# A change to a kernel

A Trainium2 kernel in Tile for eight cores. Each change is traced through the code before it is run; then its result is given, and at the end why.

## The inputs

From the reference program:

~~~python
kernel_name = 'mk_prb_d1_jaxref_r8_7c9216'
~~~

The reference program's inputs, by name, type and shape, before any split over the cores:

~~~text
L0_attn_x: bfloat16 [1, 2048, 256]
L0_attn_Wqkv: bfloat16 [768, 256]
L0_attn_Wout: bfloat16 [256, 256]
L0_ffn_gate_w: bfloat16 [32, 256]
L0_ffn_w11: bfloat16 [32, 128, 256]
L0_ffn_w33: bfloat16 [32, 128, 256]
L0_ffn_w22: bfloat16 [32, 256, 128]
L0_ffn_sw1: bfloat16 [256, 256]
L0_ffn_sw2: bfloat16 [256, 256]
L0_ffn_sw3: bfloat16 [256, 256]
~~~

## The kernel

This version passes the check below. Lines that stand in the diff are not repeated here, as marked.

~~~python
import ml_dtypes
import numpy as np
import concourse.bass as bass
from concourse import mybir
G8 = [list(range(8))]
BF = mybir.dt.bfloat16
F32 = mybir.dt.float32
ALU = mybir.AluOpType
ACTF = mybir.ActivationFunctionType
SH = ("core_a", "core_b", "hbm")
def input_shard_spec():
    return {
        "L0_attn_x": (None, SH, None),
        "L0_attn_Wout": (None, SH),
        "L0_ffn_w11": (SH, None, None),
        "L0_ffn_w33": (SH, None, None),
        "L0_ffn_w22": (SH, None, None),
        "L0_ffn_sw1": (SH, None),
        "L0_ffn_sw3": (SH, None),
        "L0_ffn_sw2": (None, SH),
    }
def _tables():
    inv = 1.0 / 10000.0 ** (np.arange(0, 16, 2, dtype=np.float32) / 16)
    pos = np.arange(2048, dtype=np.float32)
# ... lines 25 to 73 stand in the diff
            nc.sync.dma_start(
# ... lines 75 to 100 stand in the diff
        for n in range(2):
# ... lines 102 to 107 stand in the diff
                nc.tensor.transpose(tp[:, k, n * 128 : n * 128 + 128], xn[:, n, k * 128 : k * 128 + 128], ident)
        xnT_own = sb.tile([128, 2, 256], BF, name="xnT_own")
        nc.vector.tensor_copy(xnT_own[:], tp[:])
        xnT = sb.tile([128, 8, 2, 256], BF, name="xnT")
# ... lines 112 to 158 stand in the diff
                nc.tensor.matmul(lg[:, n, :], xT_own[:, k, n * 128 : n * 128 + 128], waT[:, k, 64:96], start=k == 0, stop=k == 1)
        for k in range(2):
# ... lines 161 to 168 stand in the diff
        for n in range(2):
# ... lines 170 to 178 stand in the diff
        m6 = sb.tile([128, 2, 8], F32, name="m6")
        wsel = sb.tile([128, 2, 32], F32, name="wsel")
        wsum = sb.tile([128, 2], F32, name="wsum")
        wrec = sb.tile([128, 2], F32, name="wrec")
# ... lines 183 to 188 stand in the diff
            z[:].rearrange("p n (g e) -> p (n g) e", e=4),
            pen[:].rearrange("p n g -> p (n g)").unsqueeze(2).to_broadcast([128, 16, 4]),
            ALU.add,
# ... lines 192 to 203 stand in the diff
        cT_own = sb.tile([32, 256], BF, name="cT_own")
        nc.vector.tensor_copy(cT_own[:], tpw[:])
        with tc.collective(replica_groups=G8, shared_outs=[cT_all[:, :]], sems=1) as cc:
# ... lines 207 to 274 stand in the diff
                    nc.tensor.matmul(ps[32 * j : 32 * j + 32, :], waT[:, k, c0 : c0 + 32], xch(j, k), start=k == 0, stop=k == 1)
        th = wk.tile([128, 512], BF, name="th", tag="th")
        nc.scalar.activation(th[:], gs[:], ACTF.Tanh, scale=0.5)
        a1 = wk.tile([128, 512], BF, name="a1", tag="a1")
        nc.vector.scalar_tensor_tensor(a1[:], th[:], 1.0, gs[:], ALU.add, ALU.mult)
        hs = sb.tile([128, 512], BF, name="hs")
# ... lines 281 to 302 stand in the diff
            for s, kt in enumerate(kts):
                c0 = 128 * max(0, kt - 4 * j)
                S = psS.tile([128, 2, 512], F32, name="S", tag="S")
                tiles.append((kt, c0, S))
# ... lines 307 to 319 stand in the diff
            return tiles
        def expo(j, tiles):
            res = []
            for kt, c0, S in tiles:
                P = pp.tile([128, 2, 512], BF, name="P", tag="P")
                nc.scalar.activation(P[:, :, c0:512], S[:, :, c0:512], ACTF.Exp, scale=0.25)
                if kt >= 4 * j:
                    nc.gpsimd.affine_select(
                        P[:, :, c0 : c0 + 128],
                        P[:, :, c0 : c0 + 128],
                        pattern=[[0, 2], [1, 128]],
                        compare_op=ALU.is_ge,
                        fill=0.0,
                        base=0,
                        channel_multiplier=-1,
                    )
                res.append((kt, P))
            return res
        def pv(j, ps, acc):
            for kt, P in ps:
                for qt in range(max(0, kt - 4 * j), 4):
                    for h in range(2):
# ... lines 342 to 348 stand in the diff
                        )
        def norm(j, acc):
            rec = wk.tile([128, 4, 2], F32, name="rec", tag="rec", bufs=2)
            nc.vector.reciprocal(rec[:], acc[:, :, :, 16])
            on = wk.tile([128, 4, 2, 16], BF, name="on", tag="on", bufs=2)
            nc.vector.tensor_tensor(
                on[:].rearrange("p a h d -> p (a h) d"),
                acc[:, :, :, 0:16].rearrange("p a h d -> p (a h) d"),
                rec[:].rearrange("p a h -> p (a h)").unsqueeze(2).to_broadcast([128, 8, 16]),
                ALU.mult,
# ... lines 359 to 390 stand in the diff
            fin = sb.tile([128, 1024], BF, name=f"fin{j}")
            with tc.collective(replica_groups=G8, shared_outs=[red[:], fin[:]], shared_ins=[part[:]], sems=2) as cc:
# ... lines 393 to 445 stand in the diff
~~~

## The check

Each version is built for the chip and then run in the instruction-level simulator with its race detector on. The run must end, and the outputs must be finite and agree with the reference within bounds. A version can fail by a data race, a semaphore race, a deadlock, NaN or inf, wrong values, a read of memory that it has not written, or a refusal by the build. The simulator fills memory that was never written with NaN and refuses most reads of bytes that still belong to an earlier tile. Tile gives a tile its slot at its first write; tiles of one tag take their slots in the order in which the code first writes them, while other ready work may be reordered; a deadlock over slots is found when the kernel is built. The race detector takes semaphore waits and drains, with what follows from them, as order. Queue order serves between TensorE's matmuls and transposes, except in the row-tile case below; on another engine it does not order a compute instruction's write after an earlier compute instruction's read, whatever the distance. It also counts as data races, when nothing orders them, two engines on one PSUM bank and 32-partition quadrant, reads included; two matmuls from different row tiles of one tiling mode into one bank and quadrant; and two Pool instructions in which different Q7 cores both read or both write the same 16 partitions, the cores being counted from each operand's start partition. A wait on an engine's compute instruction covers its earlier compute instructions. Most reads of SBUF or PSUM bytes last written under another tensor's name are refused, padding included.

## Change 1, to the kernel above

~~~diff
--- before.py
+++ after.py
@@ -25,49 +25,63 @@
     ang = np.outer(pos, inv)
     ang = np.concatenate([ang, ang], axis=-1)
     cos, sin = np.cos(ang).T, np.sin(ang).T
-    c = np.zeros((128, 1024), np.float32)
-    s = np.zeros((128, 1024), np.float32)
-    for half in range(2):
+    c = np.zeros((128, 512), np.float32)
+    s = np.zeros((128, 512), np.float32)
+    sel = np.zeros((128, 8), np.float32)
+    for j in range(4):
         for h in range(2):
-            r = half * 64 + h * 32
-            c[r : r + 16] = cos[:, half * 1024 : half * 1024 + 1024]
-            s[r : r + 16] = sin[:, half * 1024 : half * 1024 + 1024]
-    sel = np.zeros((128, 64), np.float32)
-    for par in range(2):
+            r = j * 32 + h * 16
+            c[r : r + 16] = cos[:, j * 512 : j * 512 + 512]
+            s[r : r + 16] = sin[:, j * 512 : j * 512 + 512]
+            sel[r : r + 16, 2 * j + h] = 1.0
+    ident = np.eye(128, dtype=np.float32)
+    b = ml_dtypes.bfloat16
+    place = np.zeros((128, 4, 2, 2, 32), np.float32)
+    for j in range(4):
         for h in range(2):
             for d in range(16):
-                p = par * 64 + h * 32 + d
-                sel[p, h * 16 + d] = 1.0
-                sel[p + 16, 32 + h * 16 + d] = 1.0
-    ident = np.eye(128, dtype=np.float32)
-    b = ml_dtypes.bfloat16
-    small = np.concatenate([ident, sel], axis=1).astype(b)
+                place[32 * j + 16 * h + d, j, :, h, d] = 1.0
+    kb = np.zeros((4, 32), np.float32)
+    kb[:, 16:] = 1.0
+    small = np.concatenate([ident, sel, kb.reshape(128, 1)], axis=1).astype(b)
+    place = place.reshape(128, 512).astype(b)
     rope = np.concatenate([c, s], axis=1).astype(b)
-    return small, rope
+    return small, rope, place
+SAFE_NORM2 = 240.0
 def kernel(tc, ins, outs):
     nc = tc.nc
     x, out = ins["L0_attn_x"], outs[0]
-    small_np, rope_np = _tables()
+    small_np, rope_np, place_np = _tables()
     small_d = nc.inline_tensor(small_np, name="small_tab")
+    place_d = nc.inline_tensor(place_np, name="place_tab")
     rope_d = nc.inline_tensor(rope_np, name="rope_tab")
     cT_all = nc.dram_tensor("cT_all", [4, 2048], BF)
     from contextlib import ExitStack
+    ET = mybir.EngineType
     with ExitStack() as es:
         sb = es.enter_context(tc.sbuf_pool(name="sb", bufs=1))
         wk = es.enter_context(tc.sbuf_pool(name="wk", bufs=4))
         pp = es.enter_context(tc.sbuf_pool(name="pp", bufs=6))
         psS = es.enter_context(tc.psum_pool(name="psS", bufs=2))
         psA = es.enter_context(tc.psum_pool(name="psA", bufs=1))
-        psG = es.enter_context(tc.psum_pool(name="psG", bufs=3))
+        psG = es.enter_context(tc.psum_pool(name="psG", bufs=1))
+        es.enter_context(tc.manual_schedule(engines={ET.PE, ET.Activation, ET.DVE, ET.Pool, ET.SP}))
         x_own = sb.tile([128, 2, 256], BF, name="x_own")
         nc.sync.dma_start(out=x_own[:], in_=x[0].rearrange("(n p) d -> p n d", p=128))
-        small = sb.tile([128, 192], BF, name="small")
+        small = sb.tile([128, 137], BF, name="small")
         nc.scalar.dma_start(out=small[:], in_=small_d[:, :])
         ident = small[:, 0:128]
+        sel8 = small[:, 128:136]
         wa = sb.tile([96, 256], BF, name="wa")
+        nc.scalar.dma_start(out=wa[64:96], in_=ins["L0_ffn_gate_w"][:, :])
         nc.scalar.dma_start(out=wa[0:32], in_=ins["L0_ffn_sw1"][:, :])
         nc.scalar.dma_start(out=wa[32:64], in_=ins["L0_ffn_sw3"][:, :])
-        nc.scalar.dma_start(out=wa[64:96], in_=ins["L0_ffn_gate_w"][:, :])
+        w11 = sb.tile([128, 4, 256], BF, name="w11")
+        w33 = sb.tile([128, 4, 256], BF, name="w33")
+        w22 = sb.tile([128, 4, 2, 128], BF, name="w22")
+        nc.scalar.dma_start(out=w11[:], in_=ins["L0_ffn_w11"].rearrange("e i d -> i e d"))
+        nc.scalar.dma_start(out=w33[:], in_=ins["L0_ffn_w33"].rearrange("e i d -> i e d"))
+        nc.scalar.dma_start(out=w22[:], in_=ins["L0_ffn_w22"].rearrange("e (p two) i -> p e two i", two=2))
         wb = sb.tile([96, 256], BF, name="wb")
         pid = nc.sync.partition_id()
         for i in range(3):
@@ -75,26 +89,36 @@
                 out=wb[32 * i : 32 * i + 32],
                 in_=ins["L0_attn_Wqkv"][bass.ds(pid * 32 + 256 * i, 32), :],
             )
+        rope = sb.tile([128, 2, 512], BF, name="rope")
+        nc.sync.dma_start(out=rope[:], in_=rope_d[:, :].rearrange("p (a f) -> p a f", a=2))
+        place = sb.tile([128, 4, 128], BF, name="place")
+        nc.sync.dma_start(out=place[:], in_=place_d[:, :].rearrange("p (j m) -> p j m", j=4))
         wc = sb.tile([128, 2, 64], BF, name="wc")
         nc.sync.dma_start(out=wc[:, :, 0:32], in_=ins["L0_attn_Wout"].rearrange("(k p) e -> p k e", p=128))
         nc.sync.dma_start(out=wc[:, :, 32:64], in_=ins["L0_ffn_sw2"].rearrange("(k p) e -> p k e", p=128))
-        w11 = sb.tile([128, 4, 256], BF, name="w11")
-        w33 = sb.tile([128, 4, 256], BF, name="w33")
-        nc.sync.dma_start(out=w11[:], in_=ins["L0_ffn_w11"].rearrange("e i d -> i e d"))
-        nc.sync.dma_start(out=w33[:], in_=ins["L0_ffn_w33"].rearrange("e i d -> i e d"))
         mhalf = sb.tile([128, 2], F32, name="mhalf")
         nc.gpsimd.memset(mhalf[:], -0.5)
+        stack = sb.tile([128, 2048], BF, name="stack")
+        Wst = sb.tile([128, 256], BF, name="Wst")
+        nc.gpsimd.memset(stack[64:128], 0.0)
         ones = sb.tile([128, 128], BF, name="ones")
         nc.vector.memset(ones[:], 1.0)
-        WQ = sb.tile([128, 2, 2, 2, 64], BF, name="WQ")
-        nc.vector.memset(WQ[:], 0.0)
+        Vaug = sb.tile([128, 16, 2, 17], BF, name="Vaug")
+        nc.vector.memset(Vaug[:, :, :, 16:17], 1.0)
+        KR = sb.tile([128, 2048], BF, name="KR")
+        QR = sb.tile([128, 2048], BF, name="QR")
         st = sb.tile([128, 2, nc.vector.BN_STATS_DIM], F32, name="st")
         mv = sb.tile([128, 2, 2], F32, name="mv")
         for n in range(2):
             nc.vector.bn_stats(out=st[:, n, :], in_=x_own[:, n, :])
+        for n in range(2):
             nc.vector.bn_aggr(out=mv[:, n, :], in_=st[:, n, :])
         veps = sb.tile([128, 2], F32, name="veps")
         nc.vector.tensor_scalar(veps[:], mv[:, :, 1], 1e-5, None, ALU.add)
+        negm = sb.tile([128, 2], F32, name="negm")
+        nc.vector.tensor_scalar(negm[:], mv[:, :, 0], -1.0, None, ALU.mult)
+        kbias = sb.tile([128, 1], F32, name="kbias")
+        nc.vector.tensor_copy(kbias[:], small[:, 136:137])
         rstd = sb.tile([128, 2], F32, name="rstd")
         nc.gpsimd.tensor_tensor(rstd[:], veps[:], mhalf[:], ALU.pow)
         xn = sb.tile([128, 2, 256], BF, name="xn")
@@ -102,6 +126,12 @@
             nc.vector.tensor_scalar(
                 xn[:, n, :], x_own[:, n, :], mv[:, n, 0:1], rstd[:, n : n + 1], ALU.subtract, ALU.mult
             )
+        tpr = psA.tile([128, 2, 256], BF, name="tpr", tag="A")
+        for k in range(2):
+            for n in range(2):
+                nc.tensor.transpose(tpr[:, k, n * 128 : n * 128 + 128], x_own[:, n, k * 128 : k * 128 + 128], ident)
+        xT_own = sb.tile([128, 2, 256], BF, name="xT_own")
+        nc.scalar.copy(xT_own[:], tpr[:])
         tp = psS.tile([128, 2, 256], BF, name="tpx", tag="S")
         for k in range(2):
             for n in range(2):
@@ -112,47 +142,13 @@
         x_all = sb.tile([128, 8, 2, 256], BF, name="x_all")
         with tc.collective(replica_groups=G8, shared_outs=[xnT[:]], sems=1) as cc:
             inc = cc.remote_dma_broadcast_einops(xnT[:], xnT_own[:], remote_sem=cc.sems[0], repeat="R p k t -> S p R k t")
-            ag = cc.last_trigger
             cc.wait_inc(cc.sems[0], inc, acquire=[xnT[:]])
-        rope = sb.tile([128, 2, 1024], BF, name="rope")
-        w22 = sb.tile([128, 4, 2, 128], BF, name="w22")
-        Vaug = sb.tile([128, 16, 2, 32], BF, name="Vaug")
-        stack = sb.tile([128, 2048], BF, name="stack")
-        Wst = sb.tile([128, 256], BF, name="Wst")
-        with tc.issue_after(ag.ins):
-            nc.gpsimd.dma_start(out=rope[:], in_=rope_d[:, :].rearrange("p (a f) -> p a f", a=2))
-            nc.gpsimd.dma_start(out=w22[:], in_=ins["L0_ffn_w22"].rearrange("e (k p) i -> p e k i", p=128))
-            nc.gpsimd.memset(Vaug[:], 1.0)
-            nc.gpsimd.memset(Wst[64:128], 0.0)
-            nc.gpsimd.memset(stack[64:128], 0.0)
-        tpa = psG.tile([128, 2, 96], BF, name="tpa", tag="G")
-        tpb = psG.tile([128, 2, 96], BF, name="tpb", tag="G")
+        nc.gpsimd.memset(Wst[64:128], 0.0)
+        tpa = psG.tile([128, 2, 96], BF, name="tpa", tag="g")
         for k in range(2):
             nc.tensor.transpose(tpa[:, k, :], wa[:, k * 128 : k * 128 + 128], small[0:96, 0:96])
         waT = sb.tile([128, 2, 96], BF, name="waT")
         nc.scalar.copy(waT[:], tpa[:])
-        for k in range(2):
-            nc.tensor.transpose(tpb[:, k, :], wb[:, k * 128 : k * 128 + 128], small[0:96, 0:96])
-        for k in range(2):
-            src = tpb[:, k, 0:64].rearrange("p (a d) -> p a d", d=16)
-            nc.vector.tensor_copy(WQ[:, k, 0].rearrange("p a (h d) -> p (a h) d", d=32)[:, :, 0:16], src)
-            rot = WQ[:, k, 1].rearrange("p a (h d two) -> p (a h) d two", d=16, two=2)
-            srp = tpb[:, k, 0:64].rearrange("p (a d two) -> p a d two", d=8, two=2)
-            nc.vector.tensor_scalar(rot[:, :, 0:8, 0], srp[:, :, :, 1], -1.0, None, ALU.mult)
-            nc.vector.tensor_copy(rot[:, :, 0:8, 1], srp[:, :, :, 0])
-        WvT = sb.tile([128, 2, 32], BF, name="WvT")
-        nc.vector.tensor_copy(WvT[:], tpb[:, :, 64:96])
-        tpc = psG.tile([64, 256], BF, name="tpc", tag="G")
-        for k in range(2):
-            nc.tensor.transpose(tpc[:, k * 128 : k * 128 + 128], wc[:, k, :], ident)
-        nc.scalar.copy(Wst[0:32], tpc[0:32])
-        nc.scalar.mul(Wst[32:64], tpc[32:64], 0.5)
-        tpr = psA.tile([128, 2, 256], BF, name="tpr", tag="A")
-        for k in range(2):
-            for n in range(2):
-                nc.tensor.transpose(tpr[:, k, n * 128 : n * 128 + 128], x_own[:, n, k * 128 : k * 128 + 128], ident)
-        xT_own = sb.tile([128, 2, 256], BF, name="xT_own")
-        nc.scalar.copy(xT_own[:], tpr[:])
         lg = psA.tile([128, 3, 32], F32, name="lg", tag="A")
         for n in range(2):
             for k in range(2):
@@ -161,8 +157,6 @@
             nc.tensor.matmul(lg[:, 2, :], ones[:], waT[:, k, 64:96], start=k == 0, stop=k == 1)
         gsum = sb.tile([128, 32], F32, name="gsum")
         nc.vector.tensor_copy(gsum[:], lg[:, 2, :])
-        negm = sb.tile([128, 2], F32, name="negm")
-        nc.vector.tensor_scalar(negm[:], mv[:, :, 0], -1.0, None, ALU.mult)
         z = sb.tile([128, 2, 32], F32, name="z")
         for n in range(2):
             nc.vector.scalar_tensor_tensor(z[:, n, :], gsum[:], negm[:, n : n + 1], lg[:, n, :], ALU.mult, ALU.add)
@@ -170,9 +164,13 @@
             nc.vector.tensor_scalar(z[:, n, :], z[:, n, :], rstd[:, n : n + 1], None, ALU.mult)
         sg = sb.tile([128, 2, 32], F32, name="sg")
         nc.scalar.activation(sg[:], z[:], ACTF.Tanh, scale=0.5)
-        nc.vector.tensor_scalar(sg[:], sg[:], 0.5, 0.5, ALU.mult, ALU.add)
         gm = sb.tile([128, 2, 8], F32, name="gm")
         nc.vector.tensor_reduce(gm[:], z[:].rearrange("p n (g e) -> p n g e", e=4), mybir.AxisListType.X, ALU.max)
+        tpb = psG.tile([128, 2, 96], BF, name="tpb", tag="u")
+        for k in range(2):
+            nc.tensor.transpose(tpb[:, k, :], wb[:, k * 128 : k * 128 + 128], small[0:96, 0:96])
+        wbT = sb.tile([128, 2, 96], BF, name="wbT")
+        nc.scalar.copy(wbT[:], tpb[:])
         m8 = sb.tile([128, 2, 8], F32, name="m8")
         pen = sb.tile([128, 2, 8], F32, name="pen")
         zm = sb.tile([128, 2, 32], F32, name="zm")
@@ -183,6 +181,7 @@
         cw = sb.tile([128, 2, 32], BF, name="cw")
         for n in range(2):
             nc.vector.max(out=m8[:, n, :], in_=gm[:, n, :])
+        for n in range(2):
             nc.vector.tensor_scalar(pen[:, n, :], gm[:, n, :], m8[:, n, 3:4], -1e30, ALU.is_lt, ALU.mult)
         nc.vector.tensor_tensor(
             zm[:].rearrange("p n (g e) -> p (n g) e", e=4),
@@ -192,12 +191,38 @@
         )
         for n in range(2):
             nc.vector.max(out=m6[:, n, :], in_=zm[:, n, :])
+        nc.vector.tensor_scalar(sg[:], sg[:], 0.5, 0.5, ALU.mult, ALU.add)
+        for n in range(2):
             nc.vector.scalar_tensor_tensor(
                 wsel[:, n, :], zm[:, n, :], m6[:, n, 5:6], sg[:, n, :], ALU.is_ge, ALU.mult, accum_out=wsum[:, n : n + 1]
             )
         nc.vector.reciprocal(wrec[:], wsum[:])
         for n in range(2):
             nc.vector.tensor_scalar(cw[:, n, :], wsel[:, n, :], wrec[:, n : n + 1], 1.25, ALU.mult, ALU.mult)
+        WR = sb.tile([128, 2, 64], BF, name="WR")
+        rot = WR[:].rearrange("p k (a two) -> p k a two", two=2)
+        srp = wbT[:, :, 0:64].rearrange("p k (a two) -> p k a two", two=2)
+        nc.vector.tensor_scalar(rot[:, :, :, 0], srp[:, :, :, 1], -1.0, None, ALU.mult)
+        nc.vector.tensor_copy(rot[:, :, :, 1], srp[:, :, :, 0])
+        w11T = sb.tile([128, 4, 2, 128], BF, name="w11T")
+        w33T = sb.tile([128, 4, 2, 128], BF, name="w33T")
+        w22T = sb.tile([128, 4, 256], BF, name="w22T")
+        for w, wt, eng in ((w11, w11T, nc.vector.tensor_copy), (w33, w33T, nc.scalar.copy)):
+            t8 = psS.tile([128, 4, 2, 128], BF, name="t8", tag="S")
+            for e in range(4):
+                for k in range(2):
+                    nc.tensor.transpose(t8[:, e, k, :], w[:, e, k * 128 : k * 128 + 128], ident)
+            eng(wt[:], t8[:])
+        t8 = psG.tile([128, 4, 2, 128], BF, name="t8", tag="y")
+        for e in range(4):
+            for k in range(2):
+                nc.tensor.transpose(t8[:, e, k, :], w22[:, e, k, :], ident)
+        nc.scalar.copy(w22T[:].rearrange("p e (d k) -> p e k d", k=2), t8[:])
+        tpc = psG.tile([64, 256], BF, name="tpc", tag="g")
+        for k in range(2):
+            nc.tensor.transpose(tpc[:, k * 128 : k * 128 + 128], wc[:, k, :], ident)
+        nc.scalar.copy(Wst[0:32], tpc[0:32])
+        nc.scalar.mul(Wst[32:64], tpc[32:64], 0.5)
         tpw = psA.tile([32, 256], BF, name="tpw", tag="A")
         for n in range(2):
             nc.tensor.transpose(tpw[:, n * 128 : n * 128 + 128], cw[:, n, :], ident)
@@ -207,68 +232,71 @@
             inc = cc.remote_dma_broadcast_einops(cT_all[:, :], cT_own[:], remote_sem=cc.sems[0], rearrange="R (S e) t -> S e (R t)")
             cc.wait_inc(cc.sems[0], inc, acquire=[cT_all[:, :]])
         cbc = sb.tile([128, 4, 2048], BF, name="cbc")
-        for j in range(4):
+        def load_cbc(j):
             nc.sync.dma_start(
                 out=cbc[:, :, 512 * j : 512 * j + 512],
                 in_=cT_all[:, 512 * j : 512 * j + 512].unsqueeze(0).to_broadcast([128, 4, 512]),
             )
-        w11T = sb.tile([128, 4, 2, 128], BF, name="w11T")
-        w33T = sb.tile([128, 4, 2, 128], BF, name="w33T")
-        w22T = sb.tile([128, 4, 256], BF, name="w22T")
-        for wi, (w, wt, eng) in enumerate(((w11, w11T, nc.vector.tensor_copy), (w33, w33T, nc.scalar.copy))):
-            t8 = psS.tile([128, 4, 2, 128], BF, name="t8", tag="S")
-            for e in range(4):
-                for k in range(2):
-                    nc.tensor.transpose(t8[:, e, k, :], w[:, e, k * 128 : k * 128 + 128], ident)
-            eng(wt[:], t8[:])
-        t8 = psS.tile([128, 4, 2, 128], BF, name="t8", tag="S")
-        for e in range(4):
-            for k in range(2):
-                nc.tensor.transpose(t8[:, e, k, :], w22[:, e, k, :], ident)
-        nc.scalar.copy(w22T[:].rearrange("p e (k d) -> p e k d", k=2), t8[:])
         def xch(j, k):
             return xnT[:, 2 * j : 2 * j + 2, k, :]
-        QT = sb.tile([128, 1024], BF, name="QT")
-        KT = sb.tile([128, 1024], BF, name="KT")
-        for a, dst in ((1, KT), (0, QT)):
-            pl = psS.tile([128, 2, 512], F32, name="pl", tag="S")
+        K4 = sb.tile([128, 512], BF, name="K4")
+        Q4 = sb.tile([128, 512], BF, name="Q4")
+        for a, dst in ((1, K4), (0, Q4)):
             pr = psS.tile([128, 2, 512], F32, name="pr", tag="S")
-            for r, ps in ((0, pl), (1, pr)):
-                for jj in range(2):
-                    for k in range(2):
-                        for half in range(2):
-                            nc.tensor.matmul(
-                                ps[half * 64 : half * 64 + 64, jj, :],
-                                WQ[:, k, r, a, :],
-                                xch(2 * half + jj, k),
-                                start=k == 0,
-                                stop=k == 1,
-                            )
-            t1 = wk.tile([128, 1024], BF, name="t1", tag="rt", bufs=2)
-            t2 = wk.tile([128, 1024], BF, name="t2", tag="rt2", bufs=2)
-            nc.vector.tensor_tensor(t1[:], pl[:].rearrange("p a f -> p (a f)"), rope[:, 0, :], ALU.mult)
-            nc.vector.tensor_tensor(t2[:], pr[:].rearrange("p a f -> p (a f)"), rope[:, 1, :], ALU.mult)
+            for r, W in ((0, wbT), (1, WR)):
+                for k in range(2):
+                    for j in range(4):
+                        nc.tensor.matmul(
+                            pr[32 * j : 32 * j + 32, r, :],
+                            W[:, k, 32 * a : 32 * a + 32],
+                            xch(j, k),
+                            start=k == 0,
+                            stop=k == 1,
+                        )
+            t1 = wk.tile([128, 512], BF, name="t1", tag="rt", bufs=2)
+            t2 = wk.tile([128, 512], BF, name="t2", tag="rt2", bufs=2)
+            nc.vector.tensor_tensor(t1[:], pr[:, 0, :], rope[:, 0, :], ALU.mult)
+            nc.vector.tensor_tensor(t2[:], pr[:, 1, :], rope[:, 1, :], ALU.mult)
             nc.vector.tensor_tensor(dst[:], t1[:], t2[:], ALU.add)
-        QX = sb.tile([128, 1024], BF, name="QX")
-        KX = sb.tile([128, 1024], BF, name="KX")
-        for src, dst in ((KT, KX), (QT, QX)):
-            nc.sync.dma_start(out=dst[64:128], in_=src[0:64])
-            nc.sync.dma_start(out=dst[0:64], in_=src[64:128])
         vps = psA.tile([128, 16, 32], F32, name="vps", tag="A")
         for kt in range(16):
             for k in range(2):
                 nc.tensor.matmul(
                     vps[:, kt, :],
                     xnT[:, kt // 2, k, (kt % 2) * 128 : (kt % 2) * 128 + 128],
-                    WvT[:, k, :],
+                    wbT[:, k, 64:96],
                     start=k == 0,
                     stop=k == 1,
                 )
-        nc.vector.tensor_copy(
-            Vaug[:, :, :, 0:16], vps[:].rearrange("p t (h d) -> p t h d", h=2)
-        )
-        gs = psG.tile([128, 512], F32, name="gs", tag="G")
-        us = psG.tile([128, 512], F32, name="us", tag="G")
+        load_cbc(0)
+        for t, dst in ((K4, KR), (Q4, QR)):
+            for jj in range(2):
+                pl = psS.tile([128, 2, 512], F32, name="pl", tag="S")
+                for i in range(2):
+                    nc.tensor.matmul(pl[:, i, :], place[:, 2 * jj + i, :], t[:], start=True, stop=True)
+                o = dst[:, 1024 * jj : 1024 * jj + 1024]
+                i_ = pl[:].rearrange("p a f -> p (a f)")
+                if t is K4:
+                    nc.scalar.activation(o, i_, ACTF.Identity, bias=kbias[:])
+                else:
+                    nc.scalar.copy(o, i_)
+        nps = psG.tile([128, 2, 4, 8], F32, name="nps", tag="y")
+        for i, t in enumerate((K4, Q4)):
+            sq = wk.tile([128, 512], BF, name="sq", tag="sq", bufs=2)
+            nc.vector.tensor_tensor(sq[:], t[:], t[:], ALU.mult)
+            for c in range(4):
+                nc.tensor.matmul(nps[:, i, c, :], sq[:, 128 * c : 128 * c + 128], sel8, start=True, stop=True)
+        nmax = sb.tile([128, 1], BF, name="nmax")
+        nc.vector.tensor_reduce(nmax[:], nps[:].rearrange("p a c e -> p (a c e)"), mybir.AxisListType.X, ALU.max)
+        ntp = psG.tile([1, 128], BF, name="ntp", tag="y")
+        nc.tensor.transpose(ntp[:], nmax[:], ident)
+        nm1 = sb.tile([1, 1], F32, name="nm1")
+        nc.vector.tensor_reduce(nm1[:], ntp[:], mybir.AxisListType.X, ALU.max)
+        flag = sb.tile([1, 1], mybir.dt.int32, name="flag")
+        nc.vector.tensor_scalar(flag[:], nm1[:], SAFE_NORM2, None, ALU.is_gt)
+        nc.vector.tensor_copy(Vaug[:, :, :, 0:16], vps[:].rearrange("p t (h d) -> p t h d", h=2))
+        gs = psG.tile([128, 512], F32, name="gs", tag="g")
+        us = psG.tile([128, 512], F32, name="us", tag="u")
         for ps, c0 in ((gs, 0), (us, 32)):
             for k in range(2):
                 for j in range(4):
@@ -281,22 +309,34 @@
         nc.vector.tensor_tensor(hs[:], a1[:], us[:], ALU.mult)
         for j in range(4):
             nc.sync.dma_start(out=stack[32:64, 512 * j : 512 * j + 512], in_=hs[32 * j : 32 * j + 32, :])
+        for j in range(1, 4):
+            load_cbc(j)
         H = sb.tile([128, 4, 2048], BF, name="H")
-        groups = [(j, [2 * i, 2 * i + 1]) for j in range(4) for i in range(2 * j + 2)]
-        def moe(j, e):
-            sl = slice(512 * j, 512 * j + 512)
-            g = psG.tile([128, 512], F32, name="g", tag="G")
-            u = psG.tile([128, 512], F32, name="u", tag="G")
+        def gu(m):
+            j, e = m // 4, m % 4
+            g = psG.tile([128, 512], F32, name="g", tag="g")
+            u = psG.tile([128, 512], F32, name="u", tag="u")
             for k in range(2):
                 nc.tensor.matmul(g[:], w11T[:, e, k, :], xch(j, k), start=k == 0, stop=k == 1)
             for k in range(2):
                 nc.tensor.matmul(u[:], w33T[:, e, k, :], xch(j, k), start=k == 0, stop=k == 1)
+            return m, g, u
+        def tanh(un):
+            m, g, u = un
             th = wk.tile([128, 512], BF, name="th", tag="th")
             nc.scalar.activation(th[:], g[:], ACTF.Tanh, scale=0.5)
+            return m, g, u, th
+        def gate(un):
+            m, g, u, th = un
             a1 = wk.tile([128, 512], BF, name="a1", tag="a1")
             nc.vector.scalar_tensor_tensor(a1[:], th[:], 1.0, g[:], ALU.add, ALU.mult)
             a2 = wk.tile([128, 512], BF, name="a2", tag="a2")
             nc.vector.tensor_tensor(a2[:], a1[:], u[:], ALU.mult)
+            return m, a2
+        def hmul(un):
+            m, a2 = un
+            j, e = m // 4, m % 4
+            sl = slice(512 * j, 512 * j + 512)
             nc.gpsimd.tensor_tensor(H[:, e, sl], a2[:], cbc[:, e, sl], ALU.mult)
         def qk(j, kts):
             tiles = []
@@ -307,13 +347,10 @@
             for h in range(2):
                 for s, (kt, c0, S) in enumerate(tiles):
                     b = s * 64 + h * 32
-                    K = KT if kt // 8 == s else KX
-                    Q = QT if j // 2 == s else QX
-                    q0 = (j % 2) * 512
                     nc.tensor.matmul(
                         S[:, h, c0:512],
-                        K[b : b + 16, (kt % 8) * 128 : (kt % 8) * 128 + 128],
-                        Q[b : b + 16, q0 + c0 : q0 + 512],
+                        KR[b : b + 32, kt * 128 : kt * 128 + 128],
+                        QR[b : b + 32, 512 * j + c0 : 512 * j + 512],
                         start=True,
                         stop=True,
                     )
@@ -342,7 +379,7 @@
                         nc.tensor.matmul(
                             acc[:, qt, h, 0:17],
                             P[:, h, qt * 128 : qt * 128 + 128],
-                            Vaug[:, kt, h, 0:17],
+                            Vaug[:, kt, h, :],
                             start=kt == 0 and qt == 0 and h == 0,
                             stop=kt == 4 * j + 3 and h == 1,
                             skip_group_check=True,
@@ -359,32 +396,39 @@
             )
             return on
         def flip(j, on):
-            tO = psG.tile([32, 512], BF, name="tO", tag="G")
+            tO = psG.tile([32, 512], BF, name="tO", tag="y")
             for qt in range(4):
                 nc.tensor.transpose(tO[:, qt * 128 : qt * 128 + 128], on[:, qt].rearrange("p h d -> p (h d)"), ident)
             nc.vector.tensor_copy(stack[0:32, 512 * j : 512 * j + 512], tO[:])
         parts = {}
-        def ymoe(j, t2):
-            y = psG.tile([128, 2, 256], F32, name="y", tag="G")
-            for n in range(2):
-                t0 = 512 * j + 256 * t2 + 128 * n
-                for e in range(4):
-                    nc.tensor.matmul(y[:, n, :], H[:, e, t0 : t0 + 128], w22T[:, e, :], start=e == 0 and n == 0, stop=False, skip_group_check=True)
-            return y
-        def yend(j, t2, y):
-            for n in range(2):
-                t0 = 512 * j + 256 * t2 + 128 * n
-                nc.tensor.matmul(y[:, n, :], stack[:, t0 : t0 + 128], Wst[:], start=False, stop=n == 1, skip_group_check=True)
+        def ymoe(t, y, first=True):
+            for e in range(4):
+                nc.tensor.matmul(
+                    y, H[:, e, 128 * t : 128 * t + 128], w22T[:, e, :],
+                    start=e == 0 and first, stop=False, skip_group_check=True,
+                )
+        def yend(t, n, y):
+            j = t // 4
+            for i in range(n):
+                nc.tensor.matmul(
+                    y[:, i, :], stack[:, 128 * (t + i) : 128 * (t + i) + 128], Wst[:],
+                    start=False, stop=i == n - 1, skip_group_check=True,
+                )
             if j not in parts:
                 parts[j] = sb.tile([128, 1024], BF, name=f"part{j}")
+            c = 256 * (t % 4)
             nc.vector.scalar_tensor_tensor(
-                parts[j][:, 512 * t2 : 512 * t2 + 512],
-                x_all[:, 2 * j + t2].rearrange("p n d -> p (n d)"),
+                parts[j][:, c : c + 256 * n],
+                x_all[:, t // 2, t % 2 : t % 2 + n].rearrange("p n d -> p (n d)"),
                 0.125,
-                y[:].rearrange("p n d -> p (n d)"),
+                y[:, 0:n].rearrange("p n d -> p (n d)"),
                 ALU.mult,
                 ALU.add,
             )
+        def ytile(t):
+            y = psG.tile([128, 1, 256], F32, name="y", tag="y")
+            ymoe(t, y[:, 0, :])
+            yend(t, 1, y)
         def exchange(j):
             part = parts[j]
             red = sb.tile([16, 1024], BF, name=f"red{j}")
@@ -393,53 +437,118 @@
                 inc = cc.remote_dma_broadcast_einops(
                     red[:], part[:], remote_sem=cc.sems[0], reduce="R (S q) f -> S q f", op=ALU.add
                 )
+                yield
                 inc2 = cc.remote_dma_broadcast_einops(fin[:], red[:], remote_sem=cc.sems[1], repeat="R q f -> S (R q) f")
+                yield
                 cc.wait_inc(cc.sems[0], inc, acquire_for_writing=[part[:]])
                 cc.wait_inc(cc.sems[1], inc2, acquire=[fin[:]])
             nc.sync.dma_start(
                 out=out[0, 512 * j : 512 * j + 512, :].rearrange("(t p) d -> p t d", p=128),
                 in_=fin[:].rearrange("p (t d) -> p t d", t=4),
             )
-        mo = [(j, e) for j in range(4) for e in range(4)]
-        ET = mybir.EngineType
-        with tc.manual_schedule(engines={ET.PE, ET.Activation, ET.DVE}):
-            for m in range(3):
-                moe(*mo[m])
-            mi = 3
-            accs = {}
-            prev = None
-            ready = []
-            ys = {}
-            with tc.collective(replica_groups=G8, shared_outs=[x_all[:]], sems=1) as cc:
-                inc = cc.remote_dma_broadcast_einops(x_all[:], x_own[:], remote_sem=cc.sems[0], repeat="R p n d -> S p R n d")
-                cc.wait_inc(cc.sems[0], inc, acquire=[x_all[:]])
-            for gi, (j, kts) in enumerate(groups + [(4, [])]):
-                tiles = qk(j, kts) if kts else None
-                if prev is not None:
-                    pj, pps, plast = prev
-                    if pj not in accs:
-                        accs[pj] = psA.tile([128, 4, 2, 32], F32, name="acc", tag="A")
-                    pv(pj, pps, accs[pj])
-                if kts:
-                    ps = expo(j, tiles)
-                if prev is not None and plast:
-                    on = norm(pj, accs[pj])
-                    if pj < 3:
-                        ready.append((gi + 1, lambda c=pj, o=on: flip(c, o)))
-                        for t2 in range(2):
-                            ready.append((gi + 2 + t2, lambda c=pj, t=t2: yend(c, t, ymoe(c, t))))
-                        ready.append((gi + 3, lambda c=pj: exchange(c)))
-                    else:
-                        flip(pj, on)
-                if mi < 16:
-                    moe(*mo[mi])
-                    mi += 1
-                while ready and ready[0][0] <= gi:
-                    ready.pop(0)[1]()
-                if gi == len(groups) - 1:
-                    for t2 in range(2):
-                        ys[t2] = ymoe(3, t2)
-                prev = (j, ps, kts[-1] == 4 * j + 3) if kts else None
-            for t2 in range(2):
-                yend(3, t2, ys[t2])
-            exchange(3)
+        un = tanh(gu(0))
+        unsafe = nc.values_load(flag[0:1, 0:1], engines=(ET.PE, ET.DVE, ET.Pool, ET.SP), min_val=0, max_val=1)
+        with tc.If(unsafe > 0):
+            mneg = sb.tile([128, 128], F32, name="mneg")
+            nc.gpsimd.memset(mneg[:], 0.0)
+            nc.gpsimd.affine_select(
+                mneg[:], mneg[:], pattern=[[-1, 128]], compare_op=ALU.is_ge, fill=-1e30, base=0, channel_multiplier=1
+            )
+            mall = sb.tile([128, 16, 2, 4], F32, name="mall")
+            mrow = sb.tile([128, 2, 16], BF, name="mrow")
+            nc.vector.memset(mall[:], -3e38)
+            for i in range(16):
+                for c in range(i // 4 + 1):
+                    w = min(512, 128 * (i + 1) - 512 * c)
+                    S = psS.tile([128, 2, 512], F32, name="S", tag="S")
+                    for h in range(2):
+                        nc.tensor.matmul(
+                            S[:, h, 0:w],
+                            QR[32 * h : 32 * h + 16, 128 * i : 128 * i + 128],
+                            KR[32 * h : 32 * h + 16, 512 * c : 512 * c + w],
+                            start=True,
+                            stop=True,
+                        )
+                    if c == i // 4:
+                        nc.vector.tensor_tensor(
+                            S[:, :, w - 128 : w],
+                            S[:, :, w - 128 : w],
+                            mneg[:].unsqueeze(1).to_broadcast([128, 2, 128]),
+                            ALU.add,
+                        )
+                    nc.vector.tensor_reduce(mall[:, i, :, c], S[:, :, 0:w], mybir.AxisListType.X, ALU.max)
+            nc.vector.tensor_reduce(
+                mrow[:].rearrange("p h i -> p i h"), mall[:], mybir.AxisListType.X, ALU.max
+            )
+            nc.vector.tensor_scalar(mrow[:], mrow[:], -1.0, None, ALU.mult)
+            mT = psG.tile([16, 2, 128], BF, name="mT", tag="y")
+            for h in range(2):
+                nc.tensor.transpose(mT[:, h, :], mrow[:, h, :], ident)
+            mTs = sb.tile([16, 2, 128], BF, name="mTs")
+            nc.vector.tensor_copy(mTs[:], mT[:])
+            for s in range(2):
+                for h in range(2):
+                    b = 64 * s + 32 * h + 16
+                    nc.sync.dma_start(out=QR[b : b + 1, :].rearrange("o (i q) -> (o i) q", i=16), in_=mTs[:, h, :])
+        groups = [(j, [2 * i, 2 * i + 1]) for j in range(4) for i in range(2 * j + 2)]
+        with tc.collective(replica_groups=G8, shared_outs=[x_all[:]], sems=1) as cc:
+            inc = cc.remote_dma_broadcast_einops(x_all[:], x_own[:], remote_sem=cc.sems[0], repeat="R p n d -> S p R n d")
+            cc.wait_inc(cc.sems[0], inc, acquire=[x_all[:]])
+        mi = 1
+        hm = None
+        prev = None
+        accs = {}
+        flips = []
+        yq = []
+        exs = []
+        ylast = {}
+        for gi, (j, kts) in enumerate(groups + [(4, [])]):
+            tiles = qk(j, kts) if kts else None
+            if prev is not None:
+                pj, pps, plast = prev
+                if pj not in accs:
+                    accs[pj] = psA.tile([128, 4, 2, 32], F32, name="acc", tag="A")
+                pv(pj, pps, accs[pj])
+            if kts:
+                ps = expo(j, tiles)
+            if hm is not None:
+                hmul(hm)
+                hm = None
+            if un is not None:
+                hm = gate(un)
+                un = None
+            if prev is not None and plast:
+                on = norm(pj, accs[pj])
+                flips.append((gi if pj == 3 else gi + 1, pj, on))
+            if flips and flips[0][0] <= gi:
+                _, fj, fo = flips.pop(0)
+                flip(fj, fo)
+                if fj < 3:
+                    yq += [(max(gi + 1, 4 * fj + 5 + 0), 4 * fj + t) for t in range(4)]
+            elif yq and yq[0][0] <= gi:
+                t = yq.pop(0)[1]
+                ytile(t)
+                if t % 4 == 3:
+                    exs.append(exchange(t // 4))
+            if mi < 16:
+                un = tanh(gu(mi))
+                mi += 1
+            elif gi >= 18 and len(ylast) < 2:
+                t2 = gi - 18
+                y = psG.tile([128, 2, 256], F32, name="yl", tag="gu"[t2])
+                for n in range(2):
+                    ymoe(12 + 2 * t2 + n, y[:, n, :], first=n == 0)
+                ylast[t2] = y
+            for ex in list(exs):
+                try:
+                    next(ex)
+                except StopIteration:
+                    exs.remove(ex)
+            prev = (j, ps, kts[-1] == 4 * j + 3) if kts else None
+        for t2 in range(2):
+            yend(12 + 2 * t2, 2, ylast[t2])
+        for ex in exs:
+            for _ in ex:
+                pass
+        for _ in exchange(3):
+            pass
~~~

### Trace

1. The hunks in order.
   - Tables: `c`, `s` become 128x512. `sel` is 128x8; new `place` (128x512) and `kb` (one column); `small` is 137 wide.
   - Pools: `psG` goes from 3 slots of one tag to 1 slot each for tags "g", "u", "y". `manual_schedule` now covers PE, Activation, DVE, Pool and SP from the start.
   - Loads: w11, w33, w22 on the Activation queue; rope and place on SP. `Vaug` is 17 wide. `KR`, `QR`, `kbias` are new.
   - Prologue: `tpr` moves before `tpx`; `tpb` goes to tag "u"; `wbT` and `WR` replace `WQ`; the w transposes move up, w22 with its row order changed.
   - Q/K: `K4`, `Q4` via `pr`, then `place` matmuls into KR, QR. New norms `nps`, `nmax`, `ntp`, `flag`.
   - MoE is split into gu, tanh, gate, hmul. qk contracts 32 rows.
   - Tail: `ytile`, `yend(t, n, y)`, `exchange` as a generator, `tc.If(unsafe > 0)`, and a new main loop.

2. PSUM space. psS is 2 slots of [128,2,512] F32, 4 banks. psA is 1 bank. psG is three tags of one bank, 3. The sum is 8. `t8` is 4*2*128*2 = 2048 bytes, `yl` is 2*256*4 = 2048, `vps` 16*32*4 = 2048, so each fits one bank.

3. RoPE operands. Does `pr[32 * j : 32 * j + 32, r, :]` match rope? Row 32j+16h+d is head h, dimension d, tokens 512j onward; `r = j * 32 + h * 16` fills the same rows. `rot[..., 0] = -srp[..., 1]`, `rot[..., 1] = srp[..., 0]` keeps the old pairing over 64 columns. The k loop is outside j, so four groups are open in one bank, each in another quadrant. The Trainium skill's PSUM page says `first_mm` clears only the quadrants the matmul writes, so they are independent.

4. Replication. `place[32*j+16*h+d, j, :, h, d] = 1` reshaped gives column s*64+h*32+d. `pl[:, i, :]` for jj=1, i=1 uses j=3 and lands in dst columns 1536..2047. Columns d>=16 of place are zero, so rows 16..31 of each quadrant come out 0; `kbias` is 1 there (`kb[:, 16:] = 1.0`), added only for K. Thus KR pad rows are 1 and QR pad rows 0. The 32-row product adds nothing, and all 128 rows of both are written.

5. Row tiles in qk. `b = s * 64 + h * 32` gives four row tiles; could two hit one bank? S of s=0 and s=1 are two slots, h picks the bank: four distinct banks. The next trip's write of a slot waits for the Exp that read it. In the If, rows 32h go to bank h likewise. No collision.

6. w22. `e (p two) i -> p e two i` puts row d at p=d//2, two=d%2. t8[:, e, k, p] is copied to `(d k)`, column 2p+k, the original d. It closes.

7. Norm test. sq [128,128] stationary and sel8 moving give [128,8]; each matmul has start and stop, so bit clearing in the shared bank destroys no sum. `ntp` [1,128] in tag "y" is first written after nmax has read nps. The flag is a 0/1 int32. Outputs `nmax` and `mrow` are BF from a max reduce; is that low-precision accumulation? A maximum rounds one value and sums nothing, though the builder's exact test is not visible.

8. Vaug: column 16 from the DVE memset, columns 0..15 from vps, read `[:, kt, h, :]` of 17. Every byte read is written. kbias comes from column 136 of small, loaded whole.

9. The main loop by hand. There are 20 groups; j=0 ends at gi 1, j=1 at 5, j=2 at 11, j=3 at 19.
   - gi=0: gate(0), gu(1). gi=1: hmul(0), gate(1), gu(2). In general hmul(gi-1); hmul(15) falls at gi=16.
   - gi=2: norm(0); gi=3: flip 0, yq from 5. t0 at 5 (hmul 0..4 issued), t1 at 6, flip 1 at 7, t2 at 8, t3 at 9 with exchange(0).
   - t4..t6 at 10..12, flip 2 at 13, t7 at 14 with exchange(1), t8..t11 at 15..18, exchange(2) at 18.
   - yl in "g" at 18 and "u" at 19, after gate(15) at 15 read those slots. flip 3 at 20. yend(12) and yend(14) fill columns 0..511 and 512..1023 of part 3.
   Each exchange takes three trips: 9-11, 14-16, 18-20. No two are open together, and yq is empty at the end.

10. Deadlock over single slots? gu(m+1) on PE needs g and u freed by gate(m), which DVE has earlier in the same trip, after tanh(m) on Activation in the previous trip. "y" alternates tO (freed by the flip copy) and y (freed by yend's read); those DVE reads depend on PE work already queued, and yend's also on `x_all`. "A" passes tpr, lg, tpw, vps, acc; norm(j) precedes the first pv of j+1. "S" goes tpx, t8, t8, pr, pr, four pl, each copied before its slot's next writer. No backward wait appears.

11. Pool and SP under fixed order. If the collective waits sit on Pool, can cores block each other? The order is xnT, cT, x_all, then hmul and exchanges on every core. A core's first exchange trigger needs only its own part, and the second needs that core's own first. On SP, `load_cbc(0)` waits for cT_all, which needs no later SP work; the hs copies and loads 1..3 follow. No cycle.

12. yield inside `with tc.collective`. Ordinary work is issued between triggers and waits; `part`, `red` and `fin` of that j are touched by none of it. ytile of the next j writes another `parts[j]`. The order of broadcasts and waits is unchanged. Whether the builder tolerates interleaving is not printed.

13. The If. S tiles, mT and QR writes occur only in the branch, yet later waits refer to them. All engines used inside (PE, DVE, Pool, SP) are in `values_load`; Activation has no instruction there. Tile owns the semaphores on both paths. Values inside: mneg keeps p >= f; mall's unused slots are -3e38; mT is [16,2,128]; row 16 of each quadrant takes minus the maximum, times KR's 1. It is right if taken.

14. Is `QR[b : b + 1, :].rearrange("o (i q) -> (o i) q", i=16)` legal? It folds one partition's row into [16,128], with dim 0 stepping 128 elements. The SBUF page's whole-row rule for dim 0 is about compute engines; the DMA page says the DGE takes the partition from dim 0. Read flat, 16*128 = 2048 elements stay inside partition b, so the bytes are the intended ones. The doubt is a builder refusal or a different reading, and it stays open. If no norm square exceeds 240, the simulator skips these DMAs, though the build still sees them.

15. Values on the safe path. Norm squares up to 240 bound scores by about 60 after the 0.25 scale; exp stays finite in BF and F32. The old code also subtracted no maximum.

16. yl accumulation. `first=n == 0`: n=0, e=0 starts the bank, so n=1 finds its bits clear and overwrites at e=0, then adds. yend adds the stack product with start False. Stack rows 64..127 and Wst rows 64..127 are zeroed on Pool, so no NaN enters.

17. Weighing. No printed line gives a certain fault. The open risks are the folded QR destination, the BF max reduce and the conditional block, all build matters. The riskiest new access is qk's 32-row read of KR and QR, closed by the full-width copies with `kbias` and zero place columns. The forecast is a pass, with a build refusal as the likeliest alternative.

Verdict before the run: it passes the check (chance of passing: 72 in 100).

### Result

The version was refused by the build.

~~~text
ValueError: I-654: neuron-cc cannot compile the DMA traced at kernel.py:544. Its destination access pattern on QR_151 is [[128, 16], [1, 128]] ([step, count] in elements, after Bass reshaped it to match the other side), starting at element 32768. Dim 0 has a step of 128, but dim 0 on SB visits partitions, which are 2048 elements apart in this tensor. To stay inside one partition, make that partition dim 0 with a count of 1 and put the steps in later dims, for example tile[p : p + 1, :].rearrange("o (a b) -> o a b", b=...). To visit several partitions, step a multiple of 2048 elements, or issue one DMA for each step of dim 0.
~~~

## Trying a fix

Step 14 located the access but accepted it as reading flat. The destination `QR[b : b + 1, :].rearrange("o (i q) -> (o i) q", i=16)` becomes [[128, 16], [1, 128]] in the message. Dim 0 on SBUF visits partitions, which are 2048 elements apart in QR, and here it steps 128. The start 32768 is 16 * 2048, so the refused DMA is that of s=0, h=0, b=16; b=48, 80 and 112 have the same form. The change added this line. The source `mTs[:, h, :]` truly spans 16 partitions, so moving the destination's split to later dims and giving the source the same [1, 16, 128] shape would put its partition step in a later dim. One repair keeps dim 0 a partition on both sides: one DMA per row of mTs, each into 128 columns of one QR partition.

~~~diff
--- before.py
+++ after.py
@@ -490,5 +490,6 @@
                 for h in range(2):
                     b = 64 * s + 32 * h + 16
-                    nc.sync.dma_start(out=QR[b : b + 1, :].rearrange("o (i q) -> (o i) q", i=16), in_=mTs[:, h, :])
+                    for i in range(16):
+                        nc.sync.dma_start(out=QR[b : b + 1, 128 * i : 128 * i + 128], in_=mTs[i : i + 1, h, :])
         groups = [(j, [2 * i, 2 * i + 1]) for j in range(4) for i in range(2 * j + 2)]
         with tc.collective(replica_groups=G8, shared_outs=[x_all[:]], sems=1) as cc:
~~~

Each destination is now one partition with 128 adjacent elements, and each source is one row of mTs, so both have shape [1, 128] and dim 0 is a real partition. The four DMAs become 64, all in the branch and on disjoint bytes of QR; no tile is added. A second fault may still show in the main loop, in the conditional's waits, or in the exchange generators. That keeps the chance moderate. Chance of passing: 57 in 100.

The patched version passed the check.

The patched version passed, so the build accepts the 64 one-row stores and refuses nothing else. No run shows whether the flag was ever set, so it is not known whether the branch's values were tested, and nothing was run on a chip. The patch cures the fault for the check: the same rows go to the same places. It gives up only the single DMA per row of `QR`. No other printed DMA has this slip.

## Why change 1 failed

The message gives the deciding rule: dim 0 on SB visits partitions, so its step has to be a whole number of rows of the tensor. The Trainium skill's DMA page supports it: the DGE takes the partition from dim 0. The build checks the branch whether or not the flag is ever set. Before the change there was no such branch and no store of row maxima, so nothing split a partition's row this way.

On a chip. The build refuses this version, so no program exists and nothing reaches a chip.

The trace in hindsight. Step 14 went wrong. It found the exact line and asked whether it is legal, then answered by reading flat: "16*128 = 2048 elements stay inside partition b, so the bytes are the intended ones." It cited the rule that the DGE takes the partition from dim 0 and did not apply it: a count of 16 in dim 0 asks for 16 partitions. It also set the SBUF page's whole-row rule aside as one for compute engines, although the DMA rule leads to the same question. The shape [128, 2048], `i=16` and the merge `(o i)` were all printed. Step 17 then listed this as an open risk and still forecast a pass, even though step 14 had noted that the build sees the branch. Its "No printed line gives a certain fault" is false, since the refused store was printed, and the riskiest new access was that store and not qk's 32-row read.

Step 13's "It is right if taken" rested on the same store and fails with it. The BF max reduces of step 7, the interleaved collectives of step 12 and the conditional block also stand in the patched version, which the build accepted.

Step 11 is also wrong, though not about this refusal. By default `cc.wait_inc` executes nothing on Pool, and later accesses of the named buffers wait. "A core's first exchange trigger needs only its own part" is false, because a broadcast with `reduce=` is a read in which each receiver pulls its slice from all eight cores' parts.

To carry over. When a DMA's SBUF side is rearranged so that a single-partition dim merges with a split of the row, write out the [step, count] of dim 0 and compare the step with the tensor's row length, also in a branch that the test may never take.
